# A change to a kernel

A Trainium2 kernel in raw Bass. Each change is traced through the code before it is run; then its result is given, and at the end why.

## The inputs

From the reference program:

~~~python
kernel_name = 'mk_xattn_ffn_d4_seqx_r8_99d41a'
~~~

The reference program's inputs, by name, type and shape:

~~~text
x: float32 [64, 64, 128]
ctx_1024: float32 [64, 64, 128]
mask_BxS2_bk0: bool [64, 64]
L0_xattn_Wq: float32 [128, 8]
L0_xattn_bq: float32 [8]
L0_xattn_Wout: float32 [128, 128]
L0_xattn_bout: float32 [128]
L0_ffn_Wr: float32 [128, 8]
L0_ffn_W1: float32 [8, 128, 512]
L0_ffn_W2: float32 [8, 512, 128]
L1_xattn_ifgate_w: float32 [16, 384]
L1_xattn_ifgate_b: float32 [16]
L1_xattn_outnorm_w: float32 [128]
L1_ffn_router_w: float32 [8, 128]
L1_ffn_router_b: float32 [8]
L1_ffn_lang_w: float32 [4, 128]
L1_ffn_lang_b: float32 [4]
L1_ffn_w1: float32 [8, 128, 512]
L1_ffn_b1: float32 [8, 512]
L1_ffn_w2: float32 [8, 512, 128]
L1_ffn_b2: float32 [8, 128]
L2_xattn_Wq: float32 [128, 128]
L2_xattn_bq: float32 [128]
L2_xattn_Wk: float32 [128, 128]
L2_xattn_bk: float32 [128]
L2_xattn_Wv: float32 [128, 128]
L2_xattn_bv: float32 [128]
L2_xattn_Wo: float32 [128, 128]
L2_xattn_bo: float32 [128]
L2_ffn_gate_w: float32 [16, 128]
L2_ffn_Wg: float32 [16, 512, 128]
L2_ffn_Wu: float32 [16, 512, 128]
L2_ffn_Wd: float32 [16, 128, 512]
L2_ffn_Sg: float32 [256, 128]
L2_ffn_Su: float32 [256, 128]
L2_ffn_Sd: float32 [128, 256]
L3_xattn_q_w: float32 [128, 128]
L3_xattn_q_b: float32 [128]
L3_xattn_kv_w: float32 [128, 256]
L3_xattn_kv_b: float32 [256]
L3_xattn_proj_w: float32 [128, 128]
L3_xattn_proj_b: float32 [128]
L3_ffn_rw1: float32 [128, 512]
L3_ffn_rb1: float32 [512]
L3_ffn_rw2: float32 [512, 8]
L3_ffn_rb2: float32 [8]
L3_ffn_W1: float32 [8, 128, 512]
L3_ffn_b1: float32 [8, 512]
L3_ffn_W2: float32 [8, 512, 128]
L3_ffn_b2: float32 [8, 128]
~~~

## The kernel

This version passes the check below. Parts that the changes do not touch are left out, as marked.

~~~python
from contextlib import ExitStack
import concourse.bass as bass
from concourse import mybir
STAGES = 8
ALU = mybir.AluOpType
ACT = mybir.ActivationFunctionType
F32 = mybir.dt.float32
I32 = mybir.dt.int32
U8 = mybir.dt.uint8
BF16 = mybir.dt.bfloat16
AX = mybir.AxisListType
P = 128
B, S, D = 64, 64, 128
T = B * S
NT = T // P
CH = 512
NC = T // CH
TPC = CH // P
FF = 512
HS = FF // P
# ... lines 21 to 27 stand in the diff
    def __init__(self, nc, ctx, dram):
        self.nc, self.ctx, self.dram, self.sems = nc, ctx, dram, []
        self.x = self.sb("x", [P, NT, D])
        self.xn = self.sb("xn", [P, NT, D])
        self.xnT = self.sb("xnT", [P, T])
        self.stats = self.sb("stats", [P, NT, 6])
        self.ctxT = self.sb("ctxT", [P, T])
        self.ident = self.sb("ident", [P, P])
        self.ones = self.sb("ones", [P, P])
        self.bank = [ctx.enter_context(nc.psum_tensor(f"bank{i}", [P, CH], F32)) for i in range(8)]
    def sb(self, name, shape, dt=F32):
        return self.ctx.enter_context(self.nc.sbuf_tensor(name, shape, dt))
    def sem(self, name):
        self.sems.append(self.nc.alloc_semaphore(name=name))
        return self.sems[-1]
    def end_stage(self):
        self.nc.clear_and_free_semaphores(self.sems)
        self.nc.all_engine_barrier()
        self.sems = []
    def scratch(self, name, shape):
        return self.nc.dram_tensor(name, shape, F32, kind="Internal").ap()
class Steps:
    def __init__(self, eng, sem):
        self.eng, self.sem, self.n = eng, sem, 0
    def __call__(self, ins):
        self.n += 1
        ins.then_inc(self.sem, 1)
        self.eng.wait_ge(self.sem, self.n)
def flat(ap):
    return ap.rearrange("p a b -> p (a b)")
def tile_stats(k, j):
    return k.nc.vector.bn_stats(k.stats[:, j, :], k.x[:, j, :])
def load_inputs(k):
    nc = k.nc
    k.ctx_loaded = k.sem("context_loaded")
    loaded = [k.sem(f"x_loaded{c}") for c in range(NC)]
    filled, padded = k.sem("consts_filled"), k.sem("pad_rows_zeroed")
    k.zeros = k.sb("zeros", [P, XROW])
    tables, attention_tables = make_tables(k), make_attention_tables(k)
    with nc.Block() as block:
        @block.sync
        def _(sp):
            rows = k.dram["x"].rearrange("b s d -> (b s) d").rearrange("(j p) d -> p j d", p=P)
            for c in range(NC):
                js = slice(c * TPC, (c + 1) * TPC)
                sp.dma_start(k.x[:, js, :], rows[:, js, :]).then_inc(loaded[c], 16)
            sp.wait_ge(filled, 1)
            sp.dma_start(k.d_xn[T:T + P, :], k.zeros[:, 0:D]).then_inc(padded, 16)
            sp.wait_ge(padded, 16)
        @block.scalar
        def _(act):
            act.dma_start(k.ctxT[:], k.dram["ctxT"]).then_inc(k.ctx_loaded, 16)
        @block.vector
        def _(dve):
            for c in range(NC):
                dve.wait_ge(loaded[c], 16)
                for t in range(TPC):
                    tile_stats(k, c * TPC + t)
        @block.gpsimd
        def _(pool):
            nc.gpsimd.memset(k.zeros[:], 0.0).then_inc(filled, 1)
            nc.gpsimd.memset(k.ones[:], 1.0)
            nc.gpsimd.memset(k.ident[:], 0.0).then_inc(filled, 1)
            pool.wait_ge(filled, 2)
            nc.gpsimd.affine_select(out=k.ident[:], in_=k.ident[:], compare_op=ALU.not_equal, fill=1.0,
                                    base=0, pattern=[[-1, P]], channel_multiplier=1)
            tables(pool)
            attention_tables(pool)
def inverse_root(step, nc, root, v, tmp):
    step(nc.vector.reciprocal(root, root))
    step(nc.vector.tensor_tensor(tmp, root, root, ALU.mult))
    step(nc.vector.tensor_tensor(tmp, tmp, v, ALU.mult))
    step(nc.vector.tensor_scalar(tmp, tmp, -0.5, 1.5, ALU.mult, ALU.add))
# ... lines 101 to 109 stand in the diff
        mv = st.enter_context(nc.sbuf_tensor(f"ln_mv{n}", [P, NT, 3], F32))
        rstd = st.enter_context(nc.sbuf_tensor(f"ln_rstd{n}", [P, NT, 3], F32))
        steps, root_done, scaled, turned = [k.sem(f"ln_{s}{n}") for s in ("steps", "root_done", "scale_ready", "turned")]
        normed = {who: k.sem(f"ln_normed_{who}{n}") for who in ("act", "dve", "pool")}
        copied = {who: k.sem(f"ln_copied_{who}{n}") for who in ("act", "dve")}
        mean, var, root, factor, shift = mv[:, :, 0], rstd[:, :, 0], rstd[:, :, 1], rstd[:, :, 2], mv[:, :, 2]
        with nc.Block() as block:
            @block.vector
            def _(dve):
                s = k.stats
                TT, TS, STT = nc.vector.tensor_tensor, nc.vector.tensor_scalar, nc.vector.scalar_tensor_tensor
                TT(mv[:, :, 1], s[:, :, 1], s[:, :, 4], ALU.subtract).then_inc(steps, 1)
                TT(mean, s[:, :, 1], s[:, :, 4], ALU.add).then_inc(steps, 1)
                TT(var, s[:, :, 2], s[:, :, 5], ALU.add).then_inc(steps, 1)
                dve.wait_ge(steps, 1)
                STT(out=mv[:, :, 1], in0=mv[:, :, 1], scalar=0.25, in1=mv[:, :, 1], op0=ALU.mult, op1=ALU.mult).then_inc(steps, 1)
                dve.wait_ge(steps, 3)
                TS(var, var, 1.0 / D, LN_EPS, ALU.mult, ALU.add).then_inc(steps, 1)
                TS(mean, mean, 0.5, None, ALU.mult).then_inc(steps, 1)
                dve.wait_ge(steps, 5)
                TT(var, var, mv[:, :, 1], ALU.add).then_inc(steps, 1)
                dve.wait_ge(root_done, 1)
                nc.vector.reciprocal(root, root).then_inc(steps, 1)
                dve.wait_ge(steps, 8)
                TT(factor, root, root, ALU.mult).then_inc(steps, 1)
                dve.wait_ge(steps, 9)
                STT(out=factor, in0=factor, scalar=-0.5, in1=var, op0=ALU.mult, op1=ALU.mult).then_inc(steps, 1)
                dve.wait_ge(steps, 10)
                STT(out=factor, in0=factor, scalar=1.5, in1=root, op0=ALU.add, op1=ALU.mult).then_inc(scaled, 1)
                dve.wait_ge(scaled, 1)
                STT(out=shift, in0=mean, scalar=-1.0, in1=factor, op0=ALU.mult, op1=ALU.mult).then_inc(scaled, 1)
                def copy(g):
                    dve.wait_ge(turned, g + 1)
                    nc.vector.tensor_copy(k.xnT[:, g * CH:(g + 1) * CH], k.bank[g][:]).then_inc(copied["dve"], 1)
                for g in range(NC):
                    for j in tiles_of("dve", g):
                        TS(k.xn[:, j, :], k.x[:, j, :], mean[:, j:j + 1], factor[:, j:j + 1],
                           ALU.subtract, ALU.mult).then_inc(normed["dve"], 1)
                    if g - 2 in DVE_COPIES:
                        copy(g - 2)
                for g in range(NC - 2, NC):
                    if g in DVE_COPIES:
                        copy(g)
            @block.gpsimd
            def _(pool):
                pool.wait_ge(scaled, 1)
                for g in range(NC):
                    for j in tiles_of("pool", g):
                        nc.gpsimd.tensor_scalar(k.xn[:, j, :], k.x[:, j, :], mean[:, j:j + 1], factor[:, j:j + 1],
                                                ALU.subtract, ALU.mult).then_inc(normed["pool"], 1)
            @block.tensor
            def _(pe):
                for g in range(NC):
                    for who in normed:
                        pe.wait_ge(normed[who], sum(len(tiles_of(who, c)) for c in range(g + 1)))
                    for i in range(TPC):
                        last = nc.tensor.transpose(k.bank[g][:, i * P:(i + 1) * P], k.xn[:, g * TPC + i, :], k.ident[:])
                    last.then_inc(turned, 1)
            @block.scalar
            def _(act):
                act.wait_ge(steps, 7)
                nc.scalar.activation(root, var, ACT.Sqrt).then_inc(root_done, 1)
                act.wait_ge(scaled, 2)
                def copy(g):
                    act.wait_ge(turned, g + 1)
                    nc.scalar.copy(k.xnT[:, g * CH:(g + 1) * CH], k.bank[g][:]).then_inc(copied["act"], 1)
                for g in range(NC):
                    for j in tiles_of("act", g):
                        nc.scalar.activation(k.xn[:, j, :], k.x[:, j, :], ACT.Identity, bias=shift[:, j:j + 1],
                                             scale=factor[:, j:j + 1]).then_inc(normed["act"], 1)
                    if g >= 2 and g - 2 not in DVE_COPIES:
                        copy(g - 2)
                for g in range(NC - 2, NC):
                    if g not in DVE_COPIES:
                        copy(g)
def autocorrelation_attention(k):
    nc = k.nc
    DH, TOP = 8, 11
    with ExitStack() as st:
        def sb(name, shape, dt=F32):
# ... lines 190 to 217 left out
        with nc.Block() as block:
            @block.sync
            def _(sp):
# ... lines 221 to 224 left out
                sp.wait_ge(ev, 2 * NC)
# ... lines 226 to 246 left out
            def _(pe):
                pe.wait_ge(wl, 64)
                pe.wait_ge(k.ctx_loaded, 16)
                for c in range(NC):
# ... lines 251 to 271 left out
                for g in range(NC):
# ... lines 273 to 280 left out
            def _(act):
                act.wait_ge(wl, 64)
                for n in range(2 * NC):
# ... lines 284 to 293 left out
            def _(dve):
# ... lines 295 to 315 left out
                for g in range(NC):
# ... lines 317 to 322 left out
def wait(eng, sem, value):
    if not isinstance(value, int) or value > 0:
        eng.wait_ge(sem, value)
def turns(eng, n, body):
    body(0)
    with eng.Fori(1, n) as i:
# ... lines 329 to 367 left out
class Moe:
    def __init__(self, k, tag, choices, w1, w2, act, b1=None, b2=None):
# ... lines 370 to 372 left out
        self.tiles = -(-tiles // RING) * RING
# ... lines 374 to 440 left out
                dve.wait_ge(exd, 1)
                step(TS(m.gate[:, 0, :], m.gate[:, 1, :], 1.0, None, ALU.add))
                step(nc.vector.reciprocal(m.gate[:, 0, :], m.gate[:, 0, :]))
                step(TT(m.gate[:, 1, :], m.gate[:, 1, :], m.gate[:, 0, :], ALU.mult))
                step(nc.vector.memset(ones_r[:], 1.0))
                dve.wait_ge(rk, 1)
                step(nc.vector.tensor_copy(cnt[:], k.bank[0][:, NE * NT:].rearrange("p (j e) -> p e j", e=NE)))
                step(nc.vector.tensor_tensor_scan(flat(cum[:]), ones_r[:], flat(cnt[:]), 0.0, ALU.mult, ALU.add))
                step(TT(exc[:], cum[:], cnt[:], ALU.subtract))
                start, n_e, tiles_e, cumt, base = [small[:, i, :] for i in range(5)]
                step(TT(n_e, cum[:, :, NT - 1], exc[:, :, 0], ALU.subtract))
                step(TS(smalli[:], n_e, float(P - 1), None, ALU.add))
                step(TS(smalli[:], smalli[:], 7, None, ALU.arith_shift_right))
                step(nc.vector.tensor_copy(tiles_e, smalli[:]))
                step(nc.vector.tensor_tensor_scan(cumt, ones_r[:, 0:NE], tiles_e, 0.0, ALU.mult, ALU.add))
                step(TT(base, cumt, tiles_e, ALU.subtract))
                step(TS(base, base, float(P), None, ALU.mult))
                step(TT(base, base, exc[:, :, 0], ALU.subtract))
                step(TT(exc[:], exc[:], bc(base, (P, NE, NT), 2), ALU.add))
                step(TT(slotv[:], k.bank[0][:, 0:NE * NT].rearrange("p (j e) -> p e j", e=NE), exc[:], ALU.add))
                for c, hot in enumerate((oh1, oh2)[:m.choices]):
                    step(TT(t1[:], hot[:], slotv[:].rearrange("p e j -> p j e"), ALU.mult))
                    step(RED(slot[:, c, :], t1[:], AX.X, ALU.add))
                n = m.choices
                step(nc.vector.tensor_copy(sloti[:, 0:n], slot[:, 0:n]))
                step(TS(sloti2[:, 0:n], sloti[:, 0:n], 7, None, ALU.arith_shift_right))
                step(TS(sloti[:, 0:n], sloti[:, 0:n], P - 1, None, ALU.bitwise_and))
                step(nc.vector.tensor_copy(ii[:, 0:n], sloti2[:, 0:n]))
                step(nc.vector.tensor_copy(ri[:, 0:n], sloti[:, 0:n]))
                fri, fii = [a[:].rearrange("p a b -> p (a b)") for a in (ri, ii)]
                for g in range(NG):
                    js = slice(g * GR, (g + 1) * GR)
                    TT(picked[:, js, :], bc(k.iota[:, 0:m.cols], (P, GR, m.cols), 1), bc(fii[:, js], (P, GR, m.cols), 2),
                       ALU.is_equal).then_inc(tile_hot, 1)
                    wait(dve, one_used, g - 1)
                    TT(ohr[:, g % 2], bc(k.iota[:], (P, GR, P), 1), bc(fri[:, js], (P, GR, P), 2), ALU.is_equal).then_inc(oh, 1)
                step = Steps(dve, late)
                step(TT(cmp_[0:1], bc(k.iota_f[0:1, 0:m.cols], (1, m.cols, NE), 2), bc(cumt[0:1], (1, m.cols, NE), 1), ALU.is_ge))
                step(RED(ef[0:1], cmp_[0:1], AX.X, ALU.add))
                step(TS(m.expert[:], ef[0:1, :], float(NE - 1), None, ALU.min))
                step(TS(padrow[:], k.iota_f[:, 0:m.cols], float(P), k.pcol[:, 1:2], ALU.mult, ALU.add))
                step(TS(padrow[:], padrow[:], float(NOTOKEN), None, ALU.add))
                step(TS(padsrc[:], k.pcol[:, 2:3], float(NOTOKEN), None, ALU.add))
                dve.wait_ge(one_used, NG)
                step(nc.vector.tensor_copy(jj[:], k.bank[1][:, 0:m.cols]))
                step(TS(ti[:], jj[:].bitcast(I32), 16, None, ALU.arith_shift_right))
                step(TS(f1[:], ti[:], 0.0, None, ALU.is_equal))
                step(TS(pp[:], ti[:], -float(NOTOKEN), None, ALU.add))
                step(TT(jj[:], padrow[:], f1[:], ALU.mult))
                step(TT(m.dst[:], jj[:], pp[:], ALU.add))
                step(TS(f2[:], pp[:], float(T), -float(T), ALU.is_ge, ALU.mult))
                step(TT(pp[:], pp[:], f2[:], ALU.add))
                step(TS(f1[:], f1[:], padsrc[:], None, ALU.mult))
                step(TT(m.src[:], pp[:], f1[:], ALU.add))
            @block.gpsimd
            def _(pool):
                for g in range(NG):
                    js = slice(g * GR, (g + 1) * GR)
                    pool.wait_ge(tile_hot, g + 1)
                    nc.gpsimd.tensor_tensor(ohi[:, js, :], picked[:, js, :], bc(k.tokval[:, js], (P, GR, m.cols), 2),
                                            ALU.mult).then_inc(scaled, 1)
            @block.scalar
            def _(act):
                act.wait_ge(steps, count_any(m))
                nc.scalar.activation(m.gate[:, 1, :], mx[:, 3, :], ACT.Exp).then_inc(exd, 1)
            @block.tensor
            def _(pe):
                pe.wait_ge(steps, count_any(m))
                nc.tensor.matmul(k.bank[0][:, 0:NE * NT], k.tri[:], flat(any_[:]), start=True, stop=True)
                nc.tensor.matmul(k.bank[0][:, NE * NT:], k.ones[:], flat(any_[:]), start=True, stop=True).then_inc(rk, 1)
                for g in range(NG):
                    pe.wait_ge(oh, g + 1)
                    pe.wait_ge(scaled, g + 1)
                    for u in range(GR):
                        at = g * GR + u
                        last = nc.tensor.matmul(k.bank[1][:, 0:m.cols], ohr[:, g % 2, u, :], ohi[:, at, :],
                                                start=at == 0, stop=at == NT * m.choices - 1)
                    last.then_inc(one_used, 1)
def count_any(m):
    return 13
# ... lines 521 to 527 stand in the diff
        def sb(name, shape, dt=F32):
            return st.enter_context(nc.sbuf_tensor(f"{tag}_{name}", shape, dt))
        xs = sb("xs", [P, RX, D])
        xsT = sb("xsT", [P, 2, P])
        w1e = sb("w1e", [P, RT, FF])
        hpre = sb("hpre", [P, 2, HS, P]) if m.b1 is not None else None
        hT = sb("hT", [P, RT, HS, P])
        y = sb("y", [P, RT, D])
        gathered = [k.sem(f"{tag}_gathered{u}") for u in range(RX)]
        scattered = [k.sem(f"{tag}_scattered{u}") for u in range(RT)]
        x_turned, x_copied, w_copied, up, biased, activated, down, y_ready = [k.sem(f"{tag}_{s}") for s in (
# ... lines 539 to 546 stand in the diff
                def gather(n, u):
                    nc.gpsimd.indirect_dma_start(xs[:, u % RX, :], None, k.d_xn,
                                                 bass.IndirectOffsetOnAxis(m.src[:, n:n + 1], 0)).then_inc(gathered[u % RX], 16)
                def scatter(n, u):
                    nc.gpsimd.indirect_dma_start(k.d_y, bass.IndirectOffsetOnAxis(m.dst[:, n:n + 1], 0),
                                                 y[:, u % RT, :], None).then_inc(scattered[u % RT], 16)
                for n in range(AHEAD):
                    gather(n, n)
                for n in range(N):
                    if n + AHEAD < N:
                        wait(pool, x_turned, n + AHEAD - RX + 1)
                        gather(n + AHEAD, n + AHEAD)
                    pool.wait_ge(y_ready, n + 1)
                    scatter(n, n)
                for u in range(RT):
                    pool.wait_ge(scattered[u], 16 * (N // RT))
            @block.tensor
            def _(pe):
                def expert_of(n):
                    return pe.value_load(m.expert[0:1, bass.ds(n, 1)], min_val=0, max_val=NE - 1)
                def turn_x(n, u, i):
                    pe.wait_ge(gathered[u % RX], 16 * (i + 1))
                    wait(pe, x_copied, n - 1)
                    nc.tensor.transpose(BT[u % 2][:, 0:P], xs[:, u % RX, :], k.ident[:]).then_inc(x_turned, 1)
                def up_proj(n, u):
                    pe.wait_ge(w_copied, n + 1)
                    pe.wait_ge(x_copied, n + 1)
                    wait(pe, up_read, n - 1)
                    for s in range(HS):
                        last = nc.tensor.matmul(BH[u % 2][:, s * P:(s + 1) * P], w1e[:, u % RT, s * P:(s + 1) * P],
                                                xsT[:, u % 2, :], start=True, stop=True)
                    last.then_inc(up, 1)
                def down_proj(n, u, e):
                    pe.wait_ge(activated, n + 1)
                    wait(pe, y_ready, n - 1)
                    for s in range(HS):
                        last = nc.tensor.matmul(BY[u % 2][:, 0:D], hT[:, u % RT, s, :], m.w2[:, bass.ds(e * FF + s * D, D)],
                                                start=s == 0, stop=s == HS - 1)
                    last.then_inc(down, 1)
                def body(i, end=False):
                    for u in range(RX):
                        n = RX * i + u
                        e = expert_of(n)
                        if not end or u + 2 < RX:
                            up_proj(n + 2, u + 2)
                        if not end or u + 3 < RX:
                            turn_x(n + 3, u + 3, i + (u + 3) // RX)
                        down_proj(n, u, e)
                turn_x(0, 0, 0)
                turn_x(1, 1, 0)
                up_proj(0, 0)
                turn_x(2, 2, 0)
                up_proj(1, 1)
                groups(pe, body)
            @block.scalar
            def _(act):
                def copy_w(n, u):
                    wait(act, up, n - RT + 1)
                    e = act.value_load(m.expert[0:1, bass.ds(n, 1)], min_val=0, max_val=NE - 1)
                    nc.scalar.copy(w1e[:, u % RT, :], m.w1[:, bass.ds(e * FF, FF)]).then_inc(w_copied, 1)
                def copy_x(n, u):
                    act.wait_ge(x_turned, n + 1)
                    wait(act, up, n - 1)
                    nc.scalar.copy(xsT[:, u % 2, :], BT[u % 2][:, 0:P]).then_inc(x_copied, 1)
                def activate(n, u):
                    wait(act, down, n - RT + 1)
                    if m.b1 is None:
                        act.wait_ge(up, n + 1)
                        src = BH[u % 2][:]
                    else:
                        act.wait_ge(biased, n + 1)
                        src = hpre[:, u % 2].rearrange("p s t -> p (s t)")
                    nc.scalar.activation(hT[:, u % RT].rearrange("p s t -> p (s t)"), src, m.act).then_inc(activated, 1)
                def body(i, end=False):
                    for u in range(RX):
                        n = RX * i + u
                        if not end or u + 3 < RX:
                            copy_x(n + 3, u + 3)
                        if not end or u + 2 < RX:
                            activate(n + 2, u + 2)
                        if not end or u + 4 < RX:
                            copy_w(n + 4, u + 4)
# ... lines 629 to 639 left out
            def _(dve):
# ... lines 641 to 647 left out
                def body(i, end=False):
                    es = [expert_of(RX * i), expert_of(RX * i + 1)] if m.b1 is not None else []
                    for u in range(RX):
                        n = RX * i + u
                        if m.b1 is not None and (not end or u + 2 < RX):
                            es.append(expert_of(n + 2))
                            bias(n + 2, u + 2, es[u + 2])
                        dve.wait_ge(down, n + 1)
                        wait(dve, scattered[u % RT], 16 * (RX // RT) * i + 16 * (u // RT))
                        if m.b2 is None:
                            nc.vector.tensor_copy(y[:, u % RT, :], BY[u % 2][:, 0:D]).then_inc(y_ready, 1)
                        else:
                            nc.vector.tensor_tensor(y[:, u % RT, :], BY[u % 2][:, 0:D], m.b2[:, bass.ds(es[u] * D, D)],
                                                    ALU.add).then_inc(y_ready, 1)
# ... lines 662 to 665 left out
def combine(k, m, more=True):
    nc, tag = k.nc, m.tag
    PARTS, TP, BUFS = 4, NT // 4, 4
    with ExitStack() as st:
# ... lines 670 to 673 left out
        with nc.Block() as block:
            def fetch(eng, which):
                for n, (c, q) in enumerate(parts):
                    if n % 2 != which:
                        continue
                    wait(eng, added, TP * (n - BUFS + 1))
                    rows = k.d_y[c * T + q * TP * P:c * T + (q + 1) * TP * P, :]
                    eng.dma_start(y[:, n % BUFS], rows.rearrange("(j p) d -> p j d", p=P)).then_inc(back[n % BUFS], 16)
# ... lines 682 to 906 left out
                def body(i):
                    for u in range(2):
                        wait(sp, e_sub, 2 * i + u - 1)
                        for h in range(2):
                            src = d_m.rearrange("b h p t -> (b h) p t")[bass.ds(4 * i + 2 * u + h, 1)]
                            sp.dma_start(mb[u][h * S:(h + 1) * S], src.broadcast_to((S, H2, S))).then_inc(m_loaded[u], 16)
# ... lines 913 to 915 left out
                def body(i):
                    for u in range(2):
                        b = 2 * i + u
                        wait(pool, s_done, b - 1)
                        nc.gpsimd.tensor_tensor(tiny[:, 2 * u:2 * u + 1], k.ones[:, 0:1], k.ones[:, 0:1], ALU.mult)
                        nc.gpsimd.tensor_tensor(km[u][:], bc(k.ctxT[:, bass.ds(b * S, S)], (P, NH, S), 1),
                                                bc(k.head8[:], (P, NH, S), 2), ALU.mult).then_inc(km_ready, 1)
# ... lines 923 to 925 left out
                def body(i):
                    for u in range(2):
                        b = 2 * i + u
                        wait(act, p_ready, b - 1)
                        act.wait_ge(e_ready, b + 1)
                        nc.scalar.activation(dm[u][:], e[u][:], ACT.Exp).then_inc(d_ready, 1)
# ... lines 932 to 934 left out
                def body(i):
                    for u in range(2):
                        b = 2 * i + u
                        pe.wait_ge(km_ready, b + 1)
                        wait(pe, p_ready, b - 1)
                        for q in range(H2):
                            last = nc.tensor.matmul(k.bank[u][:, q * P:(q + 1) * P], km[u][:, 2 * q:2 * q + 2, :].rearrange("p h s -> p (h s)"),
                                                    k.xnT[:, bass.ds(i * P, P)], start=True, stop=True)
                        last.then_inc(s_done, 1)
                    pe.wait_ge(p_ready, 2 * i + 2)
                    wait(pe, evacuated, i)
                    for q in range(H2):
                        for u in range(2):
                            last = nc.tensor.matmul(k.bank[2][:, q * P:(q + 1) * P], pt[u][:, q, :],
                                                    vb[:, bass.ds(((2 * i + u) * H2 + q) * VW, P)],
                                                    start=u == 0, stop=u == 1)
                    last.then_inc(pv_done, 1)
# ... lines 952 to 954 left out
                def body(i):
                    for u in range(2):
                        b = 2 * i + u
                        dve.wait_ge(m_loaded[u], 32 * (i + 1))
                        wait(dve, d_ready, b - 1)
                        ab = a_b[:].rearrange("p b q -> p (b q)")[:, bass.ds(b * H2, H2)]
                        nc.vector.tensor_tensor(e[u][:], bc(ab, (P, H2, S), 2), mb[u][:], ALU.subtract).then_inc(e_sub, 1)
                        dve.wait_ge(e_sub, b + 1)
                        nc.vector.tensor_tensor(e[u][:], e[u][:], bc(k.causal[:], (P, H2, S), 1), ALU.add).then_inc(e_ready, 1)
                    for u in range(2):
                        b = 2 * i + u
                        dve.wait_ge(s_done, b + 1)
                        wait(dve, pv_done, i)
                        dve.wait_ge(d_ready, b + 1)
                        nc.vector.scalar_tensor_tensor(out=pt[u][:, :, u * S:(u + 1) * S], in0=k.bank[u][:].rearrange("p (q t) -> p q t", q=H2)[:, :, u * S:(u + 1) * S],
                                                       scalar=DH ** -0.5, in1=dm[u][:], op0=ALU.mult, op1=ALU.mult).then_inc(p_ready, 1)
                    dve.wait_ge(pv_done, i + 1)
                    ho = hout[:].rearrange("p j h w -> p (j h w)")
                    nc.vector.tensor_scalar(ho[:, bass.ds(i * H2 * VW, H2 * VW)].rearrange("p (q w) -> p q w", q=H2),
                                            k.bank[2][:].rearrange("p (q w) -> p q w", q=H2)[:, :, 0:VW], 1.0, None,
                                            ALU.mult).then_inc(evacuated, 1)
# ... lines 976 to 1085 left out
def moe_mlp_router(k):
    nc = k.nc
    with ExitStack() as st:
# ... lines 1089 to 1098 left out
        with nc.Block() as block:
# ... lines 1100 to 1107 left out
            def _(pe):
# ... lines 1109 to 1118 left out
                for c in range(NC):
# ... lines 1120 to 1126 left out
                logits(NC - 1)
            @block.scalar
            def _(act):
                act.wait_ge(got, 64)
                for c in range(NC):
# ... lines 1132 to 1137 left out
            def _(dve):
                dve.wait_ge(lg_done, NC)
# ... lines 1140 to 1145 left out
def project(k, tag, jobs):
    nc = k.nc
    done, out = k.sem(f"{tag}_projected"), k.sem(f"{tag}_projection_copied")
    with nc.Block() as block:
        @block.tensor
        def _(pe):
            n = 0
            for c in range(NC):
# ... lines 1154 to 1159 left out
        def _(act):
            n = 0
            for c in range(NC):
# ... lines 1163 to 1166 left out
def masked_attention(k):
# ... lines 1168 to 1171 left out
    with ExitStack() as st:
# ... lines 1173 to 1216 left out
        with nc.Block() as block:
            @block.tensor
            def _(pe):
                for c in range(NC):
# ... lines 1221 to 1227 left out
                pe.wait_ge(v_out, NC)
# ... lines 1229 to 1280 left out
            def _(dve):
                TT = nc.vector.tensor_tensor
                for c in range(NC):
# ... lines 1284 to 1315 left out
def multi_head_attention(k):
# ... lines 1317 to 1322 left out
    with ExitStack() as st:
# ... lines 1324 to 1412 left out
        def pairs(eng, body):
            body(0)
            body(1)
            with eng.Fori(2, NT - 1) as m:
# ... lines 1417 to 1421 left out
                def body(i):
                    for u in range(2):
                        b = 2 * i + u
                        wait(pool, s_done, b - 1)
                        nc.gpsimd.tensor_tensor(tiny[:, u:u + 1], k.ones[:, 0:1], k.ones[:, 0:1], ALU.mult)
                        nc.gpsimd.tensor_tensor(qm[u][:], bc(qT[:, bass.ds(b * S, S)], (P, NH, S), 1),
                                                bc(k.head16[:], (P, NH, S), 2), ALU.mult).then_inc(qm_ready, 1)
# ... lines 1429 to 1468 left out
                def body(m):
                    at = m if isinstance(m, int) else 2
                    scores(m, 1)
                    if at >= 2:
                        project_out(m - 2)
                    if at >= 1:
                        weigh(m - 1, 1)
                    turn(m, 0)
                    if at < NT - 1:
                        scores(m + 1, 0)
                    if at >= 1:
                        turn_heads(m - 1)
                    weigh(m, 0)
                    turn(m, 1)
# ... lines 1483 to 1502 left out
                def body(m):
                    at = m if isinstance(m, int) else 2
                    copy_turned(m, 0)
                    exp(m, 1)
                    if at >= 1:
                        copy_heads(m - 1)
                    copy_turned(m, 1)
                    if at < NT - 1:
                        exp(m + 1, 0)
# ... lines 1512 to 1548 left out
                def body(m):
                    at = m if isinstance(m, int) else 2
                    shift(m, 1)
                    if at >= 1:
                        divide(m - 1, 1)
                    if at >= 2:
                        add(m - 2)
                    if at < NT - 1:
                        shift(m + 1, 0)
                    if at >= 2:
                        measure(m - 2)
                    divide(m, 0)
# ... lines 1561 to 1567 left out
def shared_expert(k):
    nc = k.nc
    SS = 2
    with ExitStack() as st:
# ... lines 1572 to 1576 left out
        with nc.Block() as block:
# ... lines 1578 to 1583 left out
            def _(pe):
# ... lines 1585 to 1593 left out
                for c in range(NC):
                    if c + 1 < NC:
# ... lines 1596 to 1604 left out
            def _(act):
                for c in range(NC):
# ... lines 1607 to 1611 left out
            def _(dve):
# ... lines 1613 to 1616 left out
                for c in range(NC):
# ... lines 1618 to 1623 left out
                add(NC - 1)
def expert_choice(k):
# ... lines 1626 to 1632 left out
    with ExitStack() as st:
# ... lines 1634 to 1638 left out
        with ExitStack() as tmp:
# ... lines 1640 to 1662 left out
            with nc.Block() as block:
# ... lines 1664 to 1681 left out
                def _(pe):
# ... lines 1683 to 1691 left out
                    with pe.Fori(0, BITS) as i:
# ... lines 1693 to 1714 left out
                    with pe.Fori(0, NX) as e:
# ... lines 1716 to 1721 left out
                def _(dve):
# ... lines 1723 to 1738 left out
                    with dve.Fori(0, BITS) as i:
# ... lines 1740 to 1808 left out
        with nc.Block() as block:
            @block.sync
            def _(sp):
                def body(i):
                    for u in range(2):
                        e = 2 * i + u
                        wait(sp, down, e - 1)
                        for dst, name in ((wg[:, u], "WgT"), (wu[:, u], "WuT")):
                            src = k.dram[name].rearrange("e d f -> (e d) f")[bass.ds(e * D, D)]
                            sp.dma_start(dst, src).then_inc(loaded[u], 16)
                        src = k.dram["WdT"].rearrange("e f d -> (e f) d")[bass.ds(e * FF, FF)]
                        sp.dma_start(wd[:, u], src.rearrange("(s h) d -> h s d", s=HS)).then_inc(loaded[u], 16)
# ... lines 1821 to 1844 left out
            def _(pe):
# ... lines 1846 to 1861 left out
                def body(i, end=False):
                    for u in range(2):
                        e = 2 * i + u
                        ahead = (i + u, 1 - u)
                        more = not (end and u)
                        for s in range(1, HS - 1):
                            up_slice(i, u, s)
                        if more:
                            turn(*ahead)
                        up_slice(i, u, HS - 1)
                        if more:
                            up_slice(*ahead, 0)
                        pe.wait_ge(mul, HS * e + HS)
                        wait(pe, y_ready, e)
                        for t in range(CT):
                            for s in range(HS):
                                last = nc.tensor.matmul(k.bank[5][:, t * P:(t + 1) * P], h[:, s, t * P:(t + 1) * P], wd[:, u, s, :],
                                                        start=s == 0, stop=s == HS - 1)
                        last.then_inc(down, 1)
# ... lines 1881 to 1883 left out
                with pe.Fori(1, NX // 2 - 1) as i:
                    body(i)
                body(NX // 2 - 1, end=True)
            @block.scalar
            def _(act):
# ... lines 1889 to 1893 left out
                def body(i, end=False):
                    for u in range(2):
                        e = 2 * i + u
                        for s in range(HS):
                            if s == HS - 1 and not (end and u):
                                copy(i + u, 1 - u)
                            act.wait_ge(up, HS * e + s + 1)
                            wait(act, mul, HS * e + s - 1)
                            nc.scalar.activation(g[:, s % 2, :], k.bank[1 + s % 2][:], ACT.Gelu).then_inc(gelu, 1)
                copy(0, 0)
                body(0)
                with act.Fori(1, NX // 2 - 1) as i:
                    body(i)
                body(NX // 2 - 1, end=True)
            @block.vector
            def _(dve):
                def body(i):
                    for u in range(2):
                        e = 2 * i + u
                        wait(dve, down, e)
                        for s in range(HS):
                            dve.wait_ge(gelu, HS * e + s + 1)
                            nc.vector.tensor_tensor(h[:, s, :], k.bank[3 + s % 2][:], g[:, s % 2, :], ALU.mult).then_inc(mul, 1)
                            if s == 0:
                                nc.vector.tensor_scalar(kept[:, u, :], xs[:, u, :, bass.ds(e + D, 1)].rearrange("p t o -> p (t o)"),
                                                        1.0, None, ALU.mult).then_inc(scores_kept, 1)
                        dve.wait_ge(down, e + 1)
                        dve.wait_ge(scores_kept, e + 1)
                        wait(dve, scattered, 32 * CT * i + 16 * CT * (u - 1))
                        for t in range(CT):
                            last = nc.vector.tensor_scalar(y[:, u, t, :], k.bank[5][:, t * P:(t + 1) * P],
                                                           kept[:, u, t:t + 1], None, ALU.mult)
                        last.then_inc(y_ready, 1)
# ... lines 1927 to 1987 left out
~~~

## The check

Each version is built for the chip and then run in the instruction-level simulator with its race detector on. The run must end, and the outputs must be finite and agree with the reference within bounds. A version can fail by a data race, a semaphore race, a deadlock, NaN or inf, wrong values, a read of memory that it has not written, or a refusal by the build. The simulator fills memory that was never written with NaN and refuses most reads of bytes that still belong to an earlier tile. The race detector takes semaphore waits and drains, with what follows from them, as order. Queue order serves between TensorE's matmuls and transposes, except in the row-tile case below; on another engine it does not order a compute instruction's write after an earlier compute instruction's read, whatever the distance. It also counts as data races, when nothing orders them, two engines on one PSUM bank and 32-partition quadrant, reads included; two matmuls from different row tiles of one tiling mode into one bank and quadrant; and two Pool instructions in which different Q7 cores both read or both write the same 16 partitions, the cores being counted from each operand's start partition. A wait on an engine's compute instruction covers its earlier compute instructions. Most reads of SBUF or PSUM bytes last written under another tensor's name are refused, padding included.

## Change 1, to the kernel above

~~~diff
--- before.py
+++ after.py
@@ -21,7 +21,7 @@
 LN_EPS = 1e-5
 BIG = 3.0e38
 NE = 8
-RING = 8
+RING = 4
 YROWS = 2 * T + 80 * P
 XROW = 144
 class Kernel:
@@ -101,9 +101,9 @@
     step(nc.vector.tensor_tensor(root, root, tmp, ALU.mult))
 def layer_norm(k, n):
     nc = k.nc
-    DVE_COPIES = (2, 5, 7)
+    DVE_COPIES = (5,)
     def owner(g, t):
-        return ("act", "dve", "pool", ("dve", "pool")[g % 2])[t]
+        return ("dve", "dve", ("act", "dve", "dve")[g % 3], ("pool", "dve")[g == NC - 1])[t]
     def tiles_of(who, g):
         return [g * TPC + t for t in range(TPC) if owner(g, t) == who]
     with ExitStack() as st:
@@ -521,7 +521,7 @@
 def experts(k, m):
     nc, tag = k.nc, m.tag
     N = m.tiles
-    RX, RT, AHEAD = 8, 4, 6
+    RX, RT, AHEAD = 4, 4, 4
     I = N // RX
     BT, BH, BY = (k.bank[0], k.bank[1]), (k.bank[2], k.bank[3]), (k.bank[4], k.bank[5])
     with ExitStack() as st:
@@ -539,8 +539,10 @@
             "x_turned", "x_copied", "w_copied", "up_done", "biased", "activated", "down_done", "y_ready")]
         up_read = activated if m.b1 is None else biased
         def groups(eng, body):
-            for i in range(I):
-                body(i, end=i == I - 1)
+            body(0)
+            with eng.Fori(1, I - 1) as i:
+                body(i)
+            body(I - 1, end=True)
         with nc.Block() as block:
             @block.gpsimd
             def _(pool):
~~~

### Trace

1. Hunks in diff order.
   - `RING = 4`: rounding of `self.tiles`, hence `N`, the loop counts and the columns of `m.expert`, `m.src` and `m.dst`.
   - `DVE_COPIES = (5,)`: which engine moves `k.bank[g]` to `k.xnT`.
   - `owner`: which engine writes each `k.xn` tile, and the counts on `normed[...]`.
   - `RX, RT, AHEAD = 4, 4, 4`: `xs` has 4 slots instead of 8, four `gathered` semaphores, gather lead 4.
   - `groups`: the unrolled loop becomes body(0), a `Fori(1, I - 1)` and an end body.

2. `RING`. `self.tiles = -(-tiles // RING) * RING` gives a multiple of 4. `I = N // RX` and `16 * (N // RT)` are then exact with RX = RT = 4. The raw count's line is left out. With T/P = 32 tiles per choice, any sufficient tile count gives at least I = 8, so body(0) and the end body are distinct and the loop between them is not empty. A smaller rounding cannot enlarge `m.cols` if it follows `tiles`; its line is left out.

3. `owner`, by group. t = 0 and 1 go to dve. t = 2 goes to act for g = 0, 3, 6 and to dve otherwise. t = 3 goes to pool for g = 0..6 and to dve for g = 7. Every tile has exactly one owner. Cumulative counts at g = 0 are act 1, dve 2, pool 1; at g = 4 act 2, dve 13, pool 5; at g = 7 act 3, dve 22, pool 7. The total is 32. PE takes its waits from the same `tiles_of`, so no wait asks for an increment that nobody makes, and none is zero.

4. Are the operands ready for the new owner? DVE needs `mean` and `factor`. `factor` is written under `scaled` and followed by `dve.wait_ge(scaled, 1)`. `mean` was written among the first six `steps`, before `dve.wait_ge(steps, 8)`. Act needs `shift` and holds `act.wait_ge(scaled, 2)`. Pool holds `scaled` at 1, and its operands are all SBUF. The tile writes hit distinct `j`, so there is no write overlap. The DVE inputs are one SBUF tensor plus two fp32 [P,1] scalars on the same start partition, which is legal.

5. Who evacuates each bank? DVE does `copy(5)` at g = 7, from `g - 2 in DVE_COPIES`. Act copies 0..4 at g = 2..6, skips 5 at g = 7, and then copies 6 and 7 in its tail. All eight are covered once. Each waits `turned >= g + 1`, and PE is by then writing other banks; bank g is not rewritten in this block. The Trainium skill's rule on two engines sharing a bank and quadrant is therefore met.

6. Can the layer norm lock? Act at g = 3 writes its tile, then waits turned 2, which needs only act's first tile. At g = 6 it writes its third tile before waiting turned 5. DVE does all its norms through g = 7 before waiting turned 6, whose other inputs are act's two tiles and pool's six. Pool waits for none of these copies. The order closes.

7. Gather ring. Prologue gathers 0..3 fill slots 0..3. At n = 0, `wait(pool, x_turned, n + AHEAD - RX + 1)` asks for 1, then gather 4 overwrites slot 0. Transpose 0 incremented `x_turned` on completion, so its read is over. A middle case, n = 17: wait 18, then gather 21 into slot 1, last read by transpose 17. The last case, n = N - 5: wait N - 4, gather N - 1. The semaphore is also safe: transpose n followed `gathered[u] >= 16 * (i + 1)`, so the next DMA on that semaphore starts only after the previous 16 landed. This matters because the Trainium skill's DMA page warns that two DMAs in flight on one semaphore can fill a count early.

8. Does AHEAD = RX starve PE? At body n PE does `up_proj(n+2)`, `turn_x(n+3)`, `down_proj(n)`. Gather n+3 is issued at pool trip n-1, after `y_ready` reaches n-1 (trip n-2) and `x_turned` reaches n. Tile n-2 was projected down in an earlier PE body, and transpose n-1 came earlier still. For n = 1, gather 4 needs only x_turned 1. No cycle.

9. Index arithmetic at the group edge. In body i, u = 0 turns tile 4i+3 with count `16 * (i + 1)`. u = 1 turns 4i+4, slot 0, with `i + (u + 3) // RX` = i+1, so 16(i+2). That is gather number i+2 on the slot. Parities `u % 2` hold because RX is even, and `u % RT` matches n mod 4. In the end body, `u + 3 < RX` allows only u = 0, tile N-1; up-projection runs for u = 0 and 1, reaching N-1. `copy_w` uses `u + 4 < RX`, never true at the end, and the previous body already loaded through N-1.

10. Weights and activations. `copy_w(n+4)` waits `up >= n+1`, so the slot read by up-projection n is free. `activate(n)` waits down n-3, covering hT slot reuse. Act's body order is copy_x(n+3), activate(n+2), copy_w(n+4); activation n+2 needs `w_copied` n+3, done two trips earlier. The prologue copies are in omitted lines.

11. Output ring. DVE waits `16 * (RX // RT) * i + 16 * (u // RT)` = 16i: none at i = 0, 16 at i = 1, 16(I-1) at the end. Slot u has exactly i earlier scatters. Scatter n+4 follows `y_ready` n+5, itself after that wait, so one scatter per semaphore is outstanding. Pool's final 16 * (N/4) matches.

12. Does Fori keep the values? `Fori(1, I - 1)` runs to I-2, as `pe.Fori(1, NX // 2 - 1)` followed by body(NX//2-1) shows. `n = RX * i + u` enters `bass.ds` and waits as an affine expression, the form the expert_choice body uses. `wait` passes non-integers directly, and with i >= 1 the smallest, `n - 1` forms, are positive. `es` is local to the body, loads 4i and 4i+1 and appends u+2, so in a full body es[0..5] exist and in the end body es[0..3]; each read es[u] or es[u+2] is present. Pool stays unrolled and makes the same number of increments.

13. Forecast. The riskiest access is gather n+4 overwriting an `xs` slot with no spare left; `wait(pool, x_turned, n + 1)` closes it. The remaining doubt lies in omitted prologues and register-indexed `value_load`. No fault was found, so a pass is forecast.

Verdict before the run: it passes the check (chance of passing: 88 in 100).

### Result

The version passed the check. It also gave the right result on a Trainium2 chip.

## Why change 1 passed

A near version failed with a data race:

~~~text
RaceCondition: Single-core race (core 0)
WRITE(f0_xs) without proper synchronization with prior op WRITE(f0_xs) that updates f0_gathered0 to 16, but this WRITE only waited on f0_gathered0 >= 0 since its last clear or decrement (64 increments before that are not counted). Both are SDMA packets (numbered per (queue, engine) ring, over the whole run, in the order their producers registered them): prior is packets on SWDGE queue 0 (qPoolDynamic) engines 0,1,2,3,4,5,6,7,8,9,10,11,12,13,14,15 (#0 on engine 0); current is packets on SWDGE queue 0 (qPoolDynamic) engines 0,1,2,3,4,5,6,7,8,9,10,11,12,13,14,15 (#4 on engine 0): same ring (engin [cut]
[cut]
~~~

From that version to this one:

~~~diff
--- before.py
+++ after.py
@@ -102,7 +102,7 @@
 def layer_norm(k, n):
     nc = k.nc
-    DVE_COPIES = (2, 5, 7)
+    DVE_COPIES = (5,)
     def owner(g, t):
-        return ("act", "dve", "pool", ("dve", "pool")[g % 2])[t]
+        return ("dve", "dve", ("act", "dve", "dve")[g % 3], ("pool", "dve")[g == NC - 1])[t]
     def tiles_of(who, g):
         return [g * TPC + t for t in range(TPC) if owner(g, t) == who]
@@ -522,5 +522,5 @@
     nc, tag = k.nc, m.tag
     N = m.tiles
-    RX, RT, AHEAD = 4, 4, 5
+    RX, RT, AHEAD = 4, 4, 4
     I = N // RX
     BT, BH, BY = (k.bank[0], k.bank[1]), (k.bank[2], k.bank[3]), (k.bank[4], k.bank[5])
~~~

The tightest place is the `xs` ring: `RX` is 4, so with this unguarded prologue the gather lead may not exceed 4. With `AHEAD` at 4, `for n in range(AHEAD)` issues gathers 0 to 3 into four different slots, each with its own `gathered` semaphore. Gather 4 is issued only in the loop, after `wait(pool, x_turned, n + AHEAD - RX + 1)` asks for 1 at n = 0. Transpose 0 made that increment, after PE had waited for `gathered[0]` at 16. So gather 0 has landed and been read before slot 0 is written again. The same holds at every trip, and at most one DMA is in flight per semaphore.

The near version had `AHEAD` at 5 with `RX` at 4. Its unguarded prologue issued gather 4 as well, and 4 % 4 is slot 0. The message fits exactly: two writes of `f0_xs`, the prior one raising `f0_gathered0` to 16, the current one having waited only for 0, packets #0 and #4 on one ring. Its in-loop gathers were guarded; gather 5 waited for `x_turned` 2. The rule comes from the message, and the DMA skill page agrees: one ring does not order the writes of two DMAs, and a semaphore shared by two in flight can fill early.

The trace in hindsight. The forecast was right. Step 7 decided it: prologue gathers 0 to 3 fill four slots, and gather 4 waits for transpose 0. The recounts agree: 3, 22 and 7 tiles per owner, wait 18 at n = 17, N - 4 at the last gather, 16i on the output ring. Steps 2, 10 and 13 left open the raw tile count, the `m.cols` line, the act prologue and the register-indexed loads; the pass settles these doubts for the inputs of this run.

To carry over. When a gather ring is shrunk, compare the lead with the slot count: count the unguarded prologue issues per slot and per semaphore, then check that the first reuse waits for the slot's reader.
